# A change to a kernel

A Trainium2 kernel in raw Bass. Each change is traced through the code before it is run; then its result is given, and at the end why.

## The inputs

From the reference program:

~~~python
kernel_name = 'mk_vit_tower_d1_tok_img4096_r4_1325e6'
~~~

The reference program's inputs, by name, type and shape:

~~~text
x: float32 [16, 128, 64, 2]
L0_tok_log_dt: float32 [128, 2]
L0_tok_Lambda: float32 [64, 2]
L0_attn_weight: float32 [1024, 1024]
L0_attn_mask: int32 [1024, 1024]
L0_ffn_W_base: float32 [1024, 1024]
L0_ffn_b_base: float32 [1024]
L0_ffn_W_router: float32 [8, 1024]
L0_ffn_b_router: float32 [8]
L0_ffn_lora_A: float32 [8, 1024, 16]
L0_ffn_lora_B: float32 [8, 16, 1024]
~~~

## The kernel

This version passes the check below. Parts that the changes do not touch are left out, as marked.

~~~python
import concourse.bass as bass
from concourse import mybir
from contextlib import ExitStack
C, H, N, L = 16, 128, 64, 1024
E, R = 8, 16
P = 128
HT = P // C
TILES = H // HT
KC = L // P
HALF = 512
NA, NB1, NB0 = 8, 8, 16
NM = NA + NB0 + NB1
SA, SB0, SB1 = slice(0, NA), slice(NA, NA + NB0), slice(NA + NB0, NM)
CAT = E * R + E
NWT = L // P
LN_EPS, REC_EPS = 1e-5, 1e-7
K_ID, K_BLK, K_MUL, K_OFF, K_COL = 0, P, 2 * P, 2 * P + NM, 2 * P + 2 * NM
COL_G, COL_H, COL_S, COL_NS, COL_BX, COL_BY, COL_HALF, COL_BQ, COL_EPS = range(9)
K_ALL = K_COL + 9
ROUND = 12582912.0
TWO_PI = 6.28318500518798828125
INV_TWO_PI = 0.15915494309189535
LOG2E, LN2_HI, LN2_LO = 1.4426950408889634, 0.693359375, -2.12194440054690583e-4
DT_STEPS = 14
ROUNDS = (slice(0, 2 * HT), slice(2 * HT, H))
ARG_STEPS, Q_NORM, Q_STEPS = 2, 10, 12
# ... lines 27 to 43 left out
def build_vit_tower(nc, x, log_dt, lam, w_attn, mask, w_base, b_base, w_router, b_router, lora_a, lora_b,
                    consts, out):
    F, FR, I32, BF = mybir.dt.float32, mybir.dt.float32r, mybir.dt.int32, mybir.dt.bfloat16
    ALU, ACT, AX = mybir.AluOpType, mybir.ActivationFunctionType, mybir.AxisListType
    with ExitStack() as ctx:
        def sb(name, shape, dt=F):
            return ctx.enter_context(nc.sbuf_tensor(name, shape, dt))
        def sb_twice(raw_name, raw_shape, raw_dt, name, shape):
            with nc.sbuf_tensor(raw_name, raw_shape, raw_dt) as raw:
                pass
            return raw, sb(name, shape, FR)
        def ps(name, shape):
            return ctx.enter_context(nc.psum_tensor(name, shape, F))
        def sem(name):
            return ctx.enter_context(nc.semaphore(name))
# ... lines 59 to 66 left out
        bias_r = sb("bias_r", [P, E])
# ... lines 68 to 95 left out
        st1, st2 = sb("st1", [P, 8]), sb("st2", [P, 2, 8])
# ... lines 97 to 100 left out
        mask_sum = sb("mask_sum", [P, NWT, L // 32])
        acc_a = ps("acc_a", [P, L])
        acc_b = ps("acc_b", [P, L])
        turnp = ps("turnp", [P, L])
        small = ps("small", [P, HALF])
        xps = ps("xps", [P, HALF])
        consts_in, ldt_in, lam_in, bias_in, lora_in, lorb_in, rt_in, x_in = (sem(n) for n in (
            "consts_in", "ldt_in", "lam_in", "bias_in", "lora_in", "lorb_in", "rt_in", "x_in"))
        wa_in = [sem(f"wa_in{j}") for j in range(NWT)]
        wb_in = [sem(f"wb_in{j}") for j in range(NWT)]
        mask_in = [sem(f"mask_in{j}") for j in range(NWT)]
        out_stored = [sem("out_stored0"), sem("out_stored1")]
        dt_step, dt_t, turn_step, arg_step, arg_a, arg_f = (sem(n) for n in (
            "dt_step", "dt_t", "turn_step", "arg_step", "arg_a", "arg_f"))
# ... lines 115 to 131 left out
        h2t_ready, h2t_hi, h2t_lo, cat_ready, gate_chain, hw_ready = (sem(n) for n in (
            "h2t_ready", "h2t_hi", "h2t_lo", "cat_ready", "gate_chain", "hw_ready"))
# ... lines 134 to 137 left out
        def col(i):
            return kst[:, K_COL + i:K_COL + i + 1]
# ... lines 140 to 145 left out
        cat_raw = wr_raw[:, :, 1, :]
        slot = [b[:, 2 * H * i:2 * H * (i + 1)].rearrange("p (s h) -> p s h", s=2)
                for b in (lb_raw, bias) for i in range(4)]
        def block_bank(j):
            bank = acc_a[:, HALF:L] if j % 2 else acc_a[:, 0:HALF] if j < NWT // 2 else small
            return bank[:, 0:L // 32]
        BY_POOL = (6,)
        CENTRE_LAST = 2
        HK = KC // 2
        def raw_half(i):
            return wa_raw[:, i // 2, (i % 2) * HALF:(i % 2 + 1) * HALF]
        def half_bank(i):
            return acc_b[:, (i % 2) * HALF:(i % 2 + 1) * HALF]
# ... lines 159 to 166 left out
        LOOP = range(2, TILES - 4)
        def steps(eng, step):
            with eng.Fori(0, len(LOOP) // 2) as i:
                for u in range(2):
                    step(i * 2 + (LOOP.start + u), (LOOP.start + u) % 2)
            for t in range(LOOP.stop, TILES):
                step(t, t % 2)
# ... lines 174 to 180 left out
        def real(t):
            return not isinstance(t, int) or 0 <= t < TILES
# ... lines 183 to 188 left out
        def x1_of(t):
            return (x2_hi, x2_lo) if at(t, 0) else (x1_hi, x1_lo)
        block = ctx.enter_context(nc.Block())
        @block.sync
        def _(sp):
            def load_x(t):
                if later(t, 1):
                    sp.wait_ge(x_twice, t)
                sp.dma_start(xn[:, :, :].rearrange("p n r -> p (n r)"), x_v[t]).then_inc(x_in, 16)
            sp.dma_start(ldt[:, :], log_dt).then_inc(ldt_in, 16)
            for j in range(NWT):
                sp.dma_start(mask_rows[j], mask[j * P:(j + 1) * P, :]).then_inc(mask_in[j], 16)
                sp.dma_start(wa_rows[j], w_attn[j * P:(j + 1) * P, :]).then_inc(wa_in[j], 16)
            load_x(1)
            for j in range(NWT):
                sp.dma_start(wb_rows[j], w_base[j * P:(j + 1) * P, :]).then_inc(wb_in[j], 16)
            for k in range(KC):
                sp.dma_start(cat_raw[:, k, 0:E * R].rearrange("p (e r) -> p e r", e=E), lora_v[k]).then_inc(lora_in, 16)
            load_x(2)
            sp.dma_start(bias_r[:, :], b_router.partition_broadcast(P)).then_inc(bias_in, 16)
            sp.wait_ge(q_ready, len(ROUNDS))
            sp.dma_start(lb_raw[:, :], lora_b.rearrange("e r l -> (e r) l")).then_inc(lorb_in, 16)
            sp.dma_start(bias[:, :], b_base.partition_broadcast(P)).then_inc(bias_in, 16)
            load_x(3)
            load_x(4)
            def store(t, par, cols=slice(0, L)):
                sp.dma_start(out_v[t][:, :, cols], h2[par][:, cols]).then_inc(out_stored[par], 16)
            sp.wait_ge(out_ready, 1)
            store(0, 0)
            def step(t, par):
                if real(t + 3):
                    load_x(t + 3)
                sp.wait_ge(out_ready, t)
                store(t - 1, 1 - par)
            steps(sp, step)
            for n in range(2):
                sp.wait_ge(out_ready, TILES + n)
                store(TILES - 1, 1, slice(n * HALF, (n + 1) * HALF))
            sp.wait_ge(out_stored[0], 8 * TILES)
            sp.wait_ge(out_stored[1], 8 * TILES + 16)
        @block.tensor
        def _(pe):
            def block_sums(j):
                pe.wait_ge(mask_summed, j + 1)
                if j >= 2:
                    pe.wait_ge(wa_masked, j - 1)
                pe.matmul(block_bank(j), kst[:, K_BLK:K_BLK + P], mask_sum[:, j, :],
                          start=True, stop=True).then_inc(blk_ready, 1)
            def dt_transposes():
                pe.wait_ge(consts_in, 16)
                pe.wait_ge(dt_step, DT_STEPS)
                for r in range(2):
                    mm = pe.transpose(small[:, r * P:(r + 1) * P], dt_p[:, r:r + 1].to_broadcast([P, P]), ident)
                mm.then_inc(dt_t, 1)
            def wa_transposes(j):
                if j < CENTRE_LAST:
                    pe.wait_ge(wa_centred, j + 1)
                else:
                    pe.wait_ge(wa_centred_last, j + 1 - CENTRE_LAST)
                for i in (2 * j, 2 * j + 1):
                    if i >= 2:
                        pe.wait_ge(wa_high, i - 1)
                        if (i - 2) // 2 in BY_POOL:
                            pe.wait_ge(wa_copied, raws(i - 1))
                        else:
                            pe.wait_ge(wa_low_direct, i - 1 - raws(i - 1))
                    for k in range(HK):
                        c = (i % 2 * HK + k) * P
                        mm = pe.transpose(half_bank(i)[:, k * P:(k + 1) * P], wa_rows[j][:, c:c + P], ident)
                    mm.then_inc(wa_t, 1)
            def wa_rows_ready(n):
                pe.wait_ge(wa_high, 2 * n)
                pe.wait_ge(wa_low, raws(2 * n) // 2)
                pe.wait_ge(wa_low_direct, 2 * n - raws(2 * n))
            def wb_half(i):
                j = i // 2
                if i >= 2:
                    pe.wait_ge(wb_high, i - 1)
                    pe.wait_ge(wb_low, i - 1)
                else:
                    pe.wait_ge(wa_high, 2 * NWT)
                    pe.wait_ge(wa_copied, raws(2 * NWT))
                    pe.wait_ge(wa_low_direct, 2 * NWT - raws(2 * NWT))
                pe.wait_ge(wb_in[j], 16)
                for k in range(HK):
                    c = (i % 2 * HK + k) * P
                    mm = pe.transpose(half_bank(i)[:, k * P:(k + 1) * P], wb_rows[j][:, c:c + P], ident)
                mm.then_inc(wb_t, 1)
            def x_transposes(t):
                pe.wait_ge(x_twice, t + 1)
                if later(t, 1):
                    pe.wait_ge(v_ready, t)
                for r in range(2):
                    mm = pe.transpose(xps[:, r * P:(r + 1) * P], xd[:, r, :, :].rearrange("p d n -> p (d n)"), ident)
                mm.then_inc(w_ready, 1)
            def k_transposed(t):
                pe.wait_ge(v_ready, t + 1)
                pe.wait_ge(b_ready, t + 1)
                for h in range(HT):
                    mm = pe.matmul(turnp[:, h * P:(h + 1) * P], b_sb[:, h, :, :].rearrange("p x y -> p (x y)"),
                                   v_sb[:, h, :, :].rearrange("p a c -> p (a c)"), start=True, stop=True)
                mm.then_inc(kt_ready, 1)
            def k_rows(t):
                pe.wait_ge(kt_hi, t + 1)
                pe.wait_ge(kt_copied, t + 1)
                for k in range(KC):
                    mm = pe.transpose(turnp[:, k * P:(k + 1) * P], kt_full[:, k, :], ident)
                mm.then_inc(h1_ready, 1)
            def h2_transposes(t, par):
                pe.wait_ge(h2_centred, t + 1)
                for k in range(KC):
                    mm = pe.transpose(turnp[:, k * P:(k + 1) * P], h2[par][:, k * P:(k + 1) * P], ident)
                mm.then_inc(h2t_ready, 1)
# ... lines 302 to 306 left out
            def product(acc, hi, lo, w_hi, w_lo, k, first, last, halves=(0, 1)):
# ... lines 308 to 310 left out
                return mm
            def first_attention(n, chunks, beside=None):
                for k in chunks:
                    mm = product(acc_a, x2_hi[:, k, :], x2_lo[:, k, :], wa_hi, wa_lo, k, k == 0, k == KC - 1, (n,))
                    if n == 1 and k == KC - 1:
                        mm.then_inc(attn_ready, 1)
                    if beside is not None and k in beside:
                        wb_half(beside[k])
            def lora_router(t):
                x_hi, x_lo = x2_of(t)
                for k in range(KC):
                    pe.matmul(small[:, 0:2 * CAT], x_hi[:, k, :], wr[:, k, :, :].rearrange("p s n -> p (s n)"),
                              start=k == 0, stop=False)
                    mm = pe.matmul(small[:, 0:CAT], x_lo[:, k, :], wr[:, k, 0, :], start=False, stop=k == KC - 1)
                mm.then_inc(cat_ready, 1)
            def gated_transpose(t):
                pe.wait_ge(hw_ready, t + 1)
                pe.transpose(small[:, 0:P], hw_sb[:, :, :].rearrange("p e r -> p (e r)"), ident).then_inc(hwt_ready, 1)
            def base(t, k, halves=(0, 1)):
                x_hi, x_lo = x2_of(t)
                product(acc_b, x_hi[:, k, :], x_lo[:, k, :], wb_hi, wb_lo, k, k == 0, False, halves)
            def experts(halves=(0, 1)):
                product(acc_b, hw_hi[:, :], hw_lo[:, :], lb_hi, lb_lo, None, False, True, halves).then_inc(ffn_ready, 1)
            def attention(t, k):
                mm = product(acc_a, x1_hi[:, k, :], x1_lo[:, k, :], wa_hi, wa_lo, k, k == 0, k == KC - 1)
                if k == KC - 1:
                    mm.then_inc(attn_ready, 1)
# ... lines 338 to 355 left out
                        h2_transposes(t, par)
                    if k == KC - 2:
                        gated_transpose(t - 1)
                    base(t - 1, k)
                pe.wait_ge(hwt_lo, t)
                experts()
            dt_transposes()
            x_transposes(0)
            block_sums(0)
            block_sums(1)
            block_sums(2)
            wa_transposes(0)
            k_transposed(0)
            wa_transposes(1)
            block_sums(3)
            wa_transposes(2)
            k_rows(0)
            block_sums(4)
            wa_transposes(3)
            block_sums(5)
            x_transposes(1)
            block_sums(6)
            wa_transposes(4)
            pe.wait_ge(kt_lo, 1)
            wa_rows_ready(NWT // 2)
            first_attention(0, range(0, 3))
            block_sums(7)
            wa_transposes(5)
            first_attention(0, range(3, 6))
            wa_transposes(6)
            first_attention(0, range(6, KC))
            wa_transposes(7)
            pe.wait_ge(rt_in, 16)
            pe.transpose(small[:, HALF - rt_rows:HALF], rt_stage, ident[0:rt_rows, 0:rt_rows]).then_inc(rt_t, 1)
            pe.wait_ge(h1_copied, 1)
            k_transposed(1)
            x_transposes(2)
            wa_rows_ready(NWT)
            first_attention(1, range(KC), {1: 0, 2: 1, 4: 2, 6: 3})
            k_rows(1)
            wb_half(4)
            wb_half(5)
            pe.wait_ge(h2_ready, 1)
            pe.wait_ge(kt_lo, 2)
            half = {0: 6, 1: 7, 2: 8, 3: 9, 4: 10, 5: 11, 6: 12, 7: 13}
            for k in range(KC):
                attention(1, k)
                if k == KC // 2:
                    pe.wait_ge(h1_copied, 2)
                    h2_transposes(0, 0)
                wb_half(half[k])
            wb_half(14)
            wb_half(15)
            pe.wait_ge(h2t_lo, 1)
            k_transposed(2)
            pe.wait_ge(cat_lo, 1)
            lora_router(0)
            pe.wait_ge(wb_high, 2 * NWT)
            pe.wait_ge(wb_low, 2 * NWT)
            for k in range(KC):
                if k == 2:
                    x_transposes(3)
                if k == KC // 2:
                    k_rows(2)
                if k == KC - 2:
                    gated_transpose(0)
                base(0, k)
            pe.wait_ge(lorb_lo, 1)
            pe.wait_ge(hwt_lo, 1)
            experts()
            steps(pe, step)
            pe.wait_ge(h2t_lo, TILES)
            pe.wait_ge(hwt_lo, TILES - 1)
            lora_router(TILES - 1)
# ... lines 430 to 441 left out
        def _(act):
            def q_tanh(r):
                hs = ROUNDS[r]
                act.wait_ge(arg_a, r + 1)
                act.activation(slot[5][:, :, hs], slot[1][:, :, hs], ACT.Tanh, scale=0.5).then_inc(tanh_done, 1)
            def q_sines(r):
                hs = ROUNDS[r]
                act.wait_ge(arg_f, r + 1)
                act.activation(slot[6][:, :, hs], slot[2][:, :, hs], ACT.Sin, scale=TWO_PI)
                act.activation(slot[7][:, :, hs], slot[2][:, :, hs], ACT.Sin, scale=TWO_PI / 2).then_inc(half_sines, 1)
            def wa_centre(j):
                act.wait_ge(wa_masked, j + 1)
                act.activation(wa_neg[:, j:j + 1], wa_sum[:, j:j + 1], ACT.Copy, scale=-1.0 / L).then_inc(wa_mean, 1)
                act.wait_ge(wa_mean, j + 1)
                act.activation(wa_rows[j], wa_rows[j], ACT.Identity, bias=wa_neg[:, j:j + 1]).then_inc(wa_centred, 1)
            def wa_copies(j):
                for i in (2 * j, 2 * j + 1):
                    act.wait_ge(wa_t, i + 1)
                    act.activation(half_of(wa_hi, i), half_bank(i), ACT.Copy).then_inc(wa_high, 1)
                    if j in BY_POOL:
                        act.activation(raw_half(i), half_bank(i), ACT.Copy).then_inc(wa_copied, 1)
            def wb_highs(i):
                act.wait_ge(wb_t, i + 1)
                if i == 0:
                    act.wait_ge(mask_summed, NWT)
                act.activation(half_of(wb_hi, i), half_bank(i), ACT.Copy).then_inc(wb_high, 1)
            def x_rows_twice(t):
                act.wait_ge(x_in, t * 16 + 16)
                if later(t, 1):
                    act.wait_ge(w_ready, t)
                for r in range(2):
                    op = act.activation(xd[:, r, :, :], xn[:, :, r].unsqueeze(1).to_broadcast([P, 2, N]), ACT.Copy)
                op.then_inc(x_twice, 1)
            def exponentials(t):
                act.wait_ge(tab_exponent, t + 1)
                if later(t, 1):
                    act.wait_ge(b_ready, t)
                act.activation(er_t[:, :, :], er_t[:, :, :], ACT.Exp).then_inc(tab_exp, 1)
            def sines(t):
                act.wait_ge(tab_phase, t + 1)
                g_a, g_b0 = g_t[:, :, 0:NA], g_t[:, :, NA:NA + NB0]
                h_a, h_b0 = h_t[:, :, 0:NA], h_t[:, :, NA:NA + NB0]
                act.activation(xy[:, 0], g_a, ACT.Sin, scale=-TWO_PI, bias=col(COL_BX))
                act.activation(xy[:, 1], h_a, ACT.Sin, scale=col(COL_S), bias=col(COL_BY))
                act.activation(pp[:, 0], a_t[:, :, :], ACT.Sin, scale=-TWO_PI, bias=col(COL_HALF))
                act.activation(pp[:, 1], u_t[:, :, SB1], ACT.Sin, scale=col(COL_S))
                act.activation(qq[:, 0], g_b0, ACT.Sin, scale=col(COL_S), bias=col(COL_BX))
                act.activation(qq[:, 1], h_b0, ACT.Sin, scale=col(COL_NS), bias=col(COL_BQ))\
                    .then_inc(tab_sin, 1)
            def exp_and_sin(t):
                exponentials(t)
                sines(t)
            def k_high(t):
                by_head = turnp[:, :].rearrange("p (h a c) -> p h a c", h=HT, a=NA)
                act.wait_ge(kt_ready, t + 1)
                act.activation(kt_full.rearrange("p a (h c) -> p h a c", c=C), by_head, ACT.Copy).then_inc(kt_copied, 1)
                if later(t, 2):
                    act.wait_ge(attn_ready, t)
                act.activation(x1_of(t)[0][:, :, :].rearrange("p a (h c) -> p h a c", c=C), by_head, ACT.Copy)\
                    .then_inc(kt_hi, 1)
            def h2_deviation(t, par):
                s = st2[:, par, :]
                act.wait_ge(h2_ready, t + 1)
                act.activation(s[:, 1:2], s[:, 0:1], ACT.Copy, scale=-1.0 / L).then_inc(h2_mean, 1)
                act.wait_ge(h2_mean, t + 1)
                act.activation(h2[par][:, :], h2[par][:, :], ACT.Identity, bias=s[:, 1:2]).then_inc(h2_centred, 1)
                act.wait_ge(h2_centred, t + 1)
                act.activation(junk[:, :], h2[par][:, :], ACT.Square, accum_out=s[:, 2:3]).then_inc(h2_square, 1)
                act.wait_ge(h2_square, t + 1)
                act.activation(s[:, 3:4], s[:, 2:3], ACT.Sqrt, scale=1.0 / L, bias=col(COL_EPS)).then_inc(h2_dev, 1)
            def k_copy(t):
                act.wait_ge(h1_ready, t + 1)
                if later(t, 1):
                    act.wait_ge(h2_ready, t)
                act.activation(h1[:, :], turnp[:, :], ACT.Copy, accum_out=st1[:, 0:1]).then_inc(h1_copied, 1)
            def k_deviation(t):
                act.wait_ge(h1_copied, t + 1)
                act.activation(st1[:, 1:2], st1[:, 0:1], ACT.Copy, scale=-1.0 / L).then_inc(h1_stat, 1)
                act.wait_ge(h1_stat, t * 2 + 1)
                act.activation(junk[:, :], h1[:, :], ACT.Square, bias=st1[:, 1:2], accum_out=st1[:, 2:3]).then_inc(h1_stat, 1)
                act.wait_ge(h1_stat, t * 2 + 2)
                act.activation(st1[:, 3:4], st1[:, 2:3], ACT.Sqrt, scale=1.0 / L, bias=col(COL_EPS)).then_inc(h1_dev, 1)
            def h2_high(t):
                act.wait_ge(h2t_ready, t + 1)
                act.activation(x2_of(t)[0][:, :, :].rearrange("p k n -> p (k n)"), turnp[:, :], ACT.Copy)\
                    .then_inc(h2t_hi, 1)
            def gated_high(t):
                act.wait_ge(hwt_ready, t + 1)
                act.activation(hw_hi[:, :], small[:, 0:P], ACT.Copy).then_inc(hwt_hi, 1)
            def step(t, par):
                act.wait_ge(ffn_ready, t - 1)
                h2_high(t - 1)
                if real(t + 2):
                    x_rows_twice(t + 2)
                    exp_and_sin(t + 2)
                if real(t + 1):
                    k_high(t + 1)
                h2_deviation(t, par)
                if real(t + 1):
                    k_copy(t + 1)
                    k_deviation(t + 1)
                gated_high(t - 1)
            act.dma_start(kst[:, :], consts).then_inc(consts_in, 16)
            act.dma_start(lam_sb[0:N, :], lam).then_inc(lam_in, 16)
            act.dma_start(lam_sb[N:P, :], lam).then_inc(lam_in, 16)
            act.dma_start(xn[:, :, :].rearrange("p n r -> p (n r)"), x_v[0]).then_inc(x_in, 16)
            act.dma_start(rt_stage, w_router.rearrange("e (k p) -> (e k) p", p=P)).then_inc(rt_in, 16)
            act.wait_ge(consts_in, 16)
            act.activation(junk[:, 0:1], col(COL_EPS), ACT.Exp)
            x_rows_twice(0)
            q_tanh(0)
            exponentials(0)
            q_sines(0)
            sines(0)
            wa_centre(0)
            wa_copies(0)
            wa_centre(1)
            k_high(0)
            wa_copies(1)
            wa_copies(2)
            k_copy(0)
            wa_copies(3)
            x_rows_twice(1)
            q_tanh(1)
            exponentials(1)
            q_sines(1)
            sines(1)
            wa_copies(4)
            wa_copies(5)
            k_deviation(0)
            wa_copies(6)
            wa_copies(7)
            x_rows_twice(2)
            wb_highs(0)
            wb_highs(1)
            k_high(1)
            wb_highs(2)
            wb_highs(3)
            exponentials(2)
            sines(2)
            wb_highs(4)
            wb_highs(5)
            k_copy(1)
            h2_deviation(0, 0)
            wb_highs(6)
            k_deviation(1)
            for i in range(7, 11):
                wb_highs(i)
            h2_high(0)
            for i in range(11, 16):
                wb_highs(i)
            act.wait_ge(lora_in, 16 * KC)
            act.wait_ge(rt_copied, 1)
            act.activation(wr[:, :, 0, :], cat_raw, ACT.Copy).then_inc(cat_hi, 1)
            k_high(2)
            h2_deviation(1, 1)
            act.wait_ge(lorb_in, 16)
            act.activation(lb_hi[:, :], lb_raw[:, :], ACT.Copy).then_inc(lorb_hi, 1)
            x_rows_twice(3)
            exp_and_sin(3)
            k_copy(2)
            k_deviation(2)
            gated_high(0)
            steps(act, step)
            act.wait_ge(attn_ready, TILES)
            h2_high(TILES - 1)
            gated_high(TILES - 1)
        @block.gpsimd
        def _(pool):
            def parameters(r):
# ... lines 612 to 657 left out
                pool.tensor_tensor(qi[:, hs], b0, m1, ALU.mult).then_inc(q_ready, 1)
            def table_b(t):
                pool.wait_ge(b_chain, t * 3 + 1)
                if t > 0:
                    pool.wait_ge(h1_ready, t)
                    pool.wait_ge(kt_lo, t)
                pool.tensor_tensor(whole(b_sb), *b_factors(0), ALU.mult).then_inc(b_chain, 1)
                pool.tensor_tensor(b_terms(h2[1]), *b_factors(1), ALU.mult).then_inc(b_chain, 1)
                pool.wait_ge(b_chain, t * 3 + 3)
                pool.tensor_tensor(whole(b_sb), whole(b_sb), b_terms(h2[1]), ALU.add).then_inc(b_ready, 1)
            def wa_centre(j):
                pool.wait_ge(wa_masked, j + 1)
                pool.tensor_scalar(wa_neg[:, j:j + 1], wa_sum[:, j:j + 1], -1.0 / L, 0.0, ALU.mult, ALU.add)\
                    .then_inc(wa_mean_last, 1)
                pool.wait_ge(wa_mean_last, j + 1 - CENTRE_LAST)
                pool.tensor_scalar(wa_rows[j], wa_rows[j], 1.0, wa_neg[:, j:j + 1], ALU.mult, ALU.add)\
                    .then_inc(wa_centred_last, 1)
            def wa_lows(j):
                pool.wait_ge(wa_copied, raws(2 * j + 2))
                pool.tensor_tensor(wa_lo[:, j], wa_rows[j].rearrange("p (k n) -> p k n", n=P), wa_hi[:, j].bitcast(F),
                                   ALU.subtract).then_inc(wa_low, 1)
            parameters(0)
            table_b(0)
            wa_centre(2)
            wa_centre(3)
            wa_centre(4)
            wa_centre(5)
            wa_centre(6)
            wa_centre(7)
            table_b(1)
            wa_lows(6)
            parameters(1)
            table_b(2)
            pool.wait_ge(cat_hi, 1)
            pool.tensor_tensor(wr[:, :, 1, :], cat_raw, wr[:, :, 0, :].bitcast(F), ALU.subtract).then_inc(cat_lo, 1)
            pool.wait_ge(lorb_hi, 1)
            pool.tensor_tensor(lb_lo[:, :], lb_raw[:, :], lb_hi[:, :].bitcast(F), ALU.subtract).then_inc(lorb_lo, 1)
            def add_bias(t, par):
                pool.wait_ge(h2t_ready, t + 1)
                pool.wait_ge(h2_dev, t + 1)
                pool.tensor_tensor(h2[par][:, :], h2[par][:, :], st2[:, par, 1:2].to_broadcast([P, L]), ALU.subtract)\
                    .then_inc(mean_added, 1)
                pool.wait_ge(mean_added, t + 1)
                pool.tensor_tensor(h2[par][:, :], h2[par][:, :], bias[:, :], ALU.add).then_inc(bias_added, 1)
            def step(t, par):
                add_bias(t - 1, 1 - par)
            pool.wait_ge(bias_in, 32)
            add_bias(0, 0)
            steps(pool, step)
            add_bias(TILES - 1, 1)
        @block.vector
        def _(dve):
            def chained(s, base):
# ... lines 711 to 716 left out
            def dt_exponential():
                link = chained(dt_step, 0)
                x_, k_, r_, p_, w_ = (b[:, :] for b in (ldt, dt_k, dt_r, dt_p, dt_w))
                dve.wait_ge(ldt_in, 16)
                link(dve.tensor_scalar(k_, x_, LOG2E, ROUND, ALU.mult, ALU.add))
                link(dve.tensor_scalar(k_, k_, ROUND, None, ALU.subtract))
# ... lines 723 to 730 left out
            def signs():
                dve.wait_ge(lam_in, 32)
                dve.tensor_scalar(gt[:, :], lam_sb[:, 0:1], 0.0, None, ALU.is_gt).then_inc(turn_step, 1)
                dve.wait_ge(turn_step, 1)
                dve.tensor_scalar(neg_gt[:, :], gt[:, :], -1.0, None, ALU.mult)
                dve.tensor_scalar(flip[:, :], gt[:, :], -2.0, 1.0, ALU.mult, ALU.add).then_inc(turn_step, 1)
                dve.wait_ge(consts_in, 16)
                dve.wait_ge(turn_step, 2)
                dve.scalar_tensor_tensor(mul[:, :], kst[:, K_OFF:K_OFF + NM], neg_gt[:, 0:1], kst[:, K_MUL:K_MUL + NM],
                                         ALU.mult, ALU.add)
            def dec_and_turn():
# ... lines 742 to 746 left out
                dve.wait_ge(turn_step, 4)
            def q_arguments(r):
                link = chained(arg_step, r * ARG_STEPS)
                hs = ROUNDS[r]
                a_, f_, k_ = slot[1], slot[2], slot[3]
                dve.tensor_scalar(a_[:, 0, hs], dec[:, hs], flip[:, 0:1], None, ALU.mult)
                dve.tensor_scalar(a_[:, 1, hs], dec[:, hs], flip[:, 0:1], float(L), ALU.mult, ALU.mult).then_inc(arg_a, 1)
                dve.tensor_scalar(f_[:, 0, hs], turn[:, hs], flip[:, 0:1], None, ALU.mult)
                link(dve.tensor_scalar(f_[:, 1, hs], turn[:, hs], flip[:, 0:1], float(L), ALU.mult, ALU.mult))
                link(dve.tensor_scalar(k_[:, :, hs], f_[:, :, hs], ROUND, -ROUND, ALU.add, ALU.add))
                dve.tensor_tensor(f_[:, :, hs], f_[:, :, hs], k_[:, :, hs], ALU.subtract).then_inc(arg_f, 1)
            def reciprocal_of_tanh(r):
                hs = ROUNDS[r]
                dve.wait_ge(tanh_done, r + 1)
                dve.wait_ge(arg_f, r + 1)
                dve.tensor_scalar(slot[3][:, :, hs], slot[5][:, :, hs], -0.5, 0.5, ALU.mult, ALU.add).then_inc(tanh_step, 1)
                dve.wait_ge(tanh_step, r + 1)
                dve.reciprocal(slot[3][:, :, hs], slot[3][:, :, hs]).then_inc(tanh_reciprocal, 1)
            def reciprocal_of_norm(r):
                dve.wait_ge(qstep, r * Q_STEPS + Q_NORM)
                dve.reciprocal(slot[1][:, 1, ROUNDS[r]], slot[1][:, 0, ROUNDS[r]]).then_inc(norm_reciprocal, 1)
            def mask_sums(j):
                dve.wait_ge(mask_in[j], 16)
                dve.tensor_reduce(mask_sum[:, j, :], mask_rows[j].rearrange("p (k b) -> p k b", b=32), AX.X, ALU.add)\
                    .then_inc(mask_summed, 1)
            def wa_mask(j):
                dve.wait_ge(blk_ready, j + 1)
                dve.wait_ge(wa_in[j], 16)
                blocks = block_bank(j).unsqueeze(2).to_broadcast([P, L // 32, 32])
                rows = wa_rows[j].rearrange("p (k b) -> p k b", b=32)
                dve.scalar_tensor_tensor(rows, blocks, 0.0, rows, ALU.is_gt, ALU.mult, accum_out=wa_sum[:, j:j + 1])\
                    .then_inc(wa_masked, 1)
            def wa_lows(j):
                for i in (2 * j, 2 * j + 1):
                    dve.wait_ge(wa_high, i + 1)
                    dve.tensor_tensor(half_of(wa_lo, i), half_bank(i), half_of(wa_hi, i).bitcast(F), ALU.subtract)\
                        .then_inc(wa_low_direct, 1)
            def wb_lows(i):
                dve.wait_ge(wb_high, i + 1)
                dve.wait_ge(wb_t, i + 1)
                dve.tensor_tensor(half_of(wb_lo, i), half_bank(i), half_of(wb_hi, i).bitcast(F), ALU.subtract)\
                    .then_inc(wb_low, 1)
# ... lines 789 to 792 left out
            def phases(t):
                link = chained(tab_chain, t * 3)
                heads = bass.ds(t * HT, HT)
                m = mul[:, :].unsqueeze(1).to_broadcast([P, HT, NM])
                dve.tensor_tensor(er_t[:, :, :], over_j(dec[:, heads], NM), m, ALU.mult).then_inc(tab_exponent, 1)
                link(dve.tensor_tensor(u_t[:, :, :], over_j(turn[:, heads], NM), m, ALU.mult))
                link(dve.tensor_scalar(k_t, u_t[:, :, :], ROUND, -ROUND, ALU.add, ALU.add))
                link(dve.tensor_tensor(u_t[:, :, :], u_t[:, :, :], k_t, ALU.subtract))
                ab = u_t[:, :, 0:NA + NB0]
                dve.scalar_tensor_tensor(g_t, ab, col(COL_G), ab, ALU.mult, ALU.max)
                dve.scalar_tensor_tensor(h_t, ab, col(COL_H), ab, ALU.mult, ALU.max)
                dve.scalar_tensor_tensor(a_t[:, :, :], u_t[:, :, SB1], -1.0, u_t[:, :, SB1], ALU.mult, ALU.max)\
                    .then_inc(tab_phase, 1)
            def table_v(t):
                heads = bass.ds(t * HT, HT)
                def q(v):
                    return v[:, heads].unsqueeze(1).unsqueeze(3).to_broadcast([P, 2, HT, NA])
                def w(r):
                    rows = xps[:, r * P:(r + 1) * P].rearrange("p (h c) -> p h c", c=C)
                    return rows.unsqueeze(2).to_broadcast([P, HT, NA, C])
                def u(i):
                    return u12[:, i].unsqueeze(3).to_broadcast([P, HT, NA, C])
                tmp4 = tmp[:, :].rearrange("p (h a c) -> p h a c", h=HT, a=NA)
                dve.wait_ge(tab_sin, t + 1)
                if not later(t, 3):
                    dve.wait_ge(q_ready, 1 if t < 2 else 2)
                dve.tensor_tensor(whole(xy), whole(xy), decay(SA, NA), ALU.mult).then_inc(v_chain, 1)
                dve.wait_ge(v_chain, t * 4 + 1)
                dve.tensor_tensor(whole(t1), whole(xy), q(qr), ALU.mult)
                dve.tensor_tensor(whole(t2), whole(xy), q(qi), ALU.mult).then_inc(v_chain, 1)
                dve.wait_ge(v_chain, t * 4 + 2)
                dve.tensor_tensor(u12[:, 0], t1[:, 0], t2[:, 1], ALU.add)
                dve.tensor_tensor(u12[:, 1], t1[:, 1], t2[:, 0], ALU.subtract).then_inc(v_chain, 1)
                dve.wait_ge(w_ready, t + 1)
                if later(t, 1):
                    dve.wait_ge(kt_ready, t)
                    dve.wait_ge(b_ready, t)
                dve.wait_ge(v_chain, t * 4 + 3)
                dve.tensor_tensor(whole(v_sb), w(0), u(0), ALU.mult)
                dve.tensor_tensor(tmp4, w(1), u(1), ALU.mult).then_inc(v_chain, 1)
                dve.wait_ge(v_chain, t * 4 + 4)
                dve.tensor_tensor(whole(v_sb), whole(v_sb), tmp4, ALU.add).then_inc(v_ready, 1)
            def decay_b(t):
                dve.wait_ge(tab_sin, t + 1)
                dve.tensor_tensor(whole(pp), whole(pp), decay(SB1, NB1), ALU.mult)
                dve.tensor_tensor(whole(qq), whole(qq), decay(SB0, NB0), ALU.mult).then_inc(b_chain, 1)
            def table_b(t):
                decay_b(t)
                dve.wait_ge(h1_ready, t)
                dve.wait_ge(kt_lo, t)
                dve.wait_ge(v_ready, t + 1)
                dve.wait_ge(b_chain, t * 3 + 1)
                dve.tensor_tensor(whole(b_sb), *b_factors(0), ALU.mult)
                dve.tensor_tensor(b_terms(tmp), *b_factors(1), ALU.mult).then_inc(b_chain, 2)
                dve.wait_ge(b_chain, t * 3 + 3)
                dve.tensor_tensor(whole(b_sb), whole(b_sb), b_terms(tmp), ALU.add).then_inc(b_ready, 1)
            def k_low(t):
                dve.wait_ge(kt_copied, t + 1)
                dve.wait_ge(kt_hi, t + 1)
                hi, lo = x1_of(t)
                if at(t, 2):
                    dve.wait_ge(attn_ready, t)
                dve.tensor_tensor(lo[:, :, :], kt_full, hi[:, :, :].bitcast(F), ALU.subtract).then_inc(kt_lo, 1)
# ... lines 856 to 865 left out
            def attention_residual(t, par):
                dve.wait_ge(attn_ready, t + 1)
                dve.wait_ge(rs1_chain, t * 4 + 4)
                dve.scalar_tensor_tensor(h2[par][:, :], acc_a[:, :], st1[:, 4:5], h1[:, :], ALU.mult, ALU.add,
                                         accum_out=st2[:, par, 0:1]).then_inc(h2_ready, 1)
            def gates(t, par):
                link = chained(gate_chain, t * 9)
                z, cnt, tot, inv, cand, w = (gs[:, i, :] for i in range(6))
                z_j = z.unsqueeze(1).to_broadcast([P, E, E])
                z_i = z.unsqueeze(2).to_broadcast([P, E, E])
                dve.wait_ge(cat_ready, t + 1)
                dve.wait_ge(rs2_chain, t * 4 + 4)
                link(dve.tensor_copy(cat[:, :], small[:, CAT:2 * CAT]))
                link(dve.tensor_tensor(cat[:, :], small[:, 0:CAT], cat[:, :], ALU.add))
                link(dve.scalar_tensor_tensor(z, cat[:, E * R:CAT], st2[:, par, 4:5], bias_r[:, :], ALU.mult, ALU.add))
                link(dve.tensor_tensor(gate[:, 0], z_j, z_i, ALU.is_ge))
                dve.tensor_reduce(cnt, gate[:, 0], AX.X, ALU.add)
                link(dve.tensor_tensor(gate[:, 1], gate[:, 0], z_j, ALU.mult))
                dve.reciprocal(inv, cnt)
                link(dve.tensor_reduce(tot, gate[:, 1], AX.X, ALU.add))
                link(dve.scalar_tensor_tensor(cand, tot, -1.0, inv, ALU.add, ALU.mult))
                link(dve.tensor_reduce(tau[:, :], cand, AX.X, ALU.max))
                link(dve.tensor_scalar(w, z, tau[:, 0:1], 0.0, ALU.subtract, ALU.max))
                dve.tensor_tensor(hw_sb[:, :, :], cat[:, 0:E * R].rearrange("p (e r) -> p e r", e=E),
                                  w.unsqueeze(2).to_broadcast([P, E, R]), ALU.mult).then_inc(hw_ready, 1)
            def h2_low(t):
                dve.wait_ge(h2t_hi, t + 1)
                hi, lo = x2_of(t)
                dve.tensor_tensor(lo[:, :, :].rearrange("p k n -> p (k n)"), turnp[:, :],
                                  hi[:, :, :].bitcast(F).rearrange("p k n -> p (k n)"), ALU.subtract)\
                    .then_inc(h2t_lo, 1)
            def gated_low(t):
                dve.wait_ge(hwt_hi, t + 1)
                dve.tensor_tensor(hw_lo[:, :], small[:, 0:P], hw_hi[:, :].bitcast(F), ALU.subtract).then_inc(hwt_lo, 1)
            def result(t, par, cols=slice(0, L)):
                dve.wait_ge(bias_added, t + 1)
                h = h2[par][:, cols]
                dve.scalar_tensor_tensor(h, acc_b[:, cols], st2[:, par, 4:5], h, ALU.mult, ALU.add).then_inc(out_ready, 1)
            def h1_reciprocal(t):
                reciprocal_deviation(st1, h1_dev, rs1_chain, t)
            def h2_reciprocal(t, par):
                reciprocal_deviation(st2[:, par, :], h2_dev, rs2_chain, t)
            def step(t, par):
# ... lines 909 to 923 left out
                if at(t, TILES - 1):
                    h2_low(t)
                dve.wait_ge(ffn_ready, t)
                result(t - 1, 1 - par)
            dt_exponential()
            signs()
            dec_and_turn()
            q_arguments(0)
            phases(0)
            reciprocal_of_tanh(0)
            mask_sums(0)
            mask_sums(1)
            wa_mask(0)
            mask_sums(2)
            decay_b(0)
            wa_mask(1)
            reciprocal_of_norm(0)
            table_v(0)
            wa_lows(0)
            mask_sums(3)
            wa_mask(2)
            mask_sums(4)
            wa_mask(3)
            q_arguments(1)
            k_low(0)
            wa_lows(1)
            phases(1)
            wa_lows(2)
            mask_sums(5)
            wa_mask(4)
            mask_sums(6)
            wa_lows(3)
            wa_mask(5)
            reciprocal_of_tanh(1)
            mask_sums(7)
            wa_mask(6)
            wa_lows(4)
            wa_mask(7)
            wa_lows(5)
            decay_b(1)
            table_v(1)
            wa_lows(7)
            h1_reciprocal(0)
            dve.wait_ge(rt_t, 1)
            dve.tensor_copy(cat_raw[:, :, E * R:CAT],
                            small[:, HALF - rt_rows:HALF].rearrange("p (e k) -> p k e", e=E)).then_inc(rt_copied, 1)
            wb_lows(0)
            wb_lows(1)
            k_low(1)
            phases(2)
            wb_lows(2)
            wb_lows(3)
            attention_residual(0, 0)
            wb_lows(4)
            wb_lows(5)
            decay_b(2)
            h1_reciprocal(1)
            reciprocal_of_norm(1)
            for i in range(6, 10):
                wb_lows(i)
            table_v(2)
            wb_lows(10)
            h2_low(0)
            for i in range(11, 2 * NWT):
                wb_lows(i)
            dve.wait_ge(b_ready, 3)
            attention_residual(1, 1)
            phases(3)
            dve.wait_ge(bias_in, 32)
            h2_reciprocal(0, 0)
            k_low(2)
            gates(0, 0)
            table_v(3)
            gated_low(0)
            dve.wait_ge(ffn_ready, 1)
            result(0, 0)
            steps(dve, step)
            h2_reciprocal(TILES - 1, 1)
            gates(TILES - 1, 1)
            gated_low(TILES - 1)
# ... lines 1004 to 1006 left out
_INS = ['x', 'L0_tok_log_dt', 'L0_tok_Lambda', 'L0_attn_weight', 'L0_attn_mask', 'L0_ffn_W_base', 'L0_ffn_b_base',
        'L0_ffn_W_router', 'L0_ffn_b_router', 'L0_ffn_lora_A', 'L0_ffn_lora_B']
def kernel(**inputs):
# ... lines 1010 to 1018 left out
    for name, a in arrays.items():
        args.append(nc.dram_tensor(name, a.shape, _mybir.dt.from_np(a.dtype), kind="ExternalInput").ap())
    out = nc.dram_tensor("out", (C, H, L), _mybir.dt.float32, kind="ExternalOutput").ap()
# ... lines 1022 to 1024 left out
~~~

## The check

Each version is built for the chip and then run in the instruction-level simulator with its race detector on. The run must end, and the outputs must be finite and agree with the reference within bounds. A version can fail by a data race, a semaphore race, a deadlock, NaN or inf, wrong values, a read of memory that it has not written, or a refusal by the build. The simulator fills memory that was never written with NaN and refuses most reads of bytes that still belong to an earlier tile.

## Change 1, to the kernel above

~~~diff
--- before.py
+++ after.py
@@ -104,8 +104,8 @@
         turnp = ps("turnp", [P, L])
         small = ps("small", [P, HALF])
         xps = ps("xps", [P, HALF])
-        consts_in, ldt_in, lam_in, bias_in, lora_in, lorb_in, rt_in, x_in = (sem(n) for n in (
-            "consts_in", "ldt_in", "lam_in", "bias_in", "lora_in", "lorb_in", "rt_in", "x_in"))
+        consts_in, ldt_in, lam_in, bias_in, biasr_in, lora_in, lorb_in, rt_in, x_in = (sem(n) for n in (
+            "consts_in", "ldt_in", "lam_in", "bias_in", "biasr_in", "lora_in", "lorb_in", "rt_in", "x_in"))
         wa_in = [sem(f"wa_in{j}") for j in range(NWT)]
         wb_in = [sem(f"wb_in{j}") for j in range(NWT)]
         mask_in = [sem(f"mask_in{j}") for j in range(NWT)]
@@ -149,7 +149,7 @@
         def block_bank(j):
             bank = acc_a[:, HALF:L] if j % 2 else acc_a[:, 0:HALF] if j < NWT // 2 else small
             return bank[:, 0:L // 32]
-        BY_POOL = (6,)
+        BY_POOL = (1, 3, 4, 6)
         CENTRE_LAST = 2
         HK = KC // 2
         def raw_half(i):
@@ -205,7 +205,7 @@
             for k in range(KC):
                 sp.dma_start(cat_raw[:, k, 0:E * R].rearrange("p (e r) -> p e r", e=E), lora_v[k]).then_inc(lora_in, 16)
             load_x(2)
-            sp.dma_start(bias_r[:, :], b_router.partition_broadcast(P)).then_inc(bias_in, 16)
+            sp.dma_start(bias_r[:, :], b_router.partition_broadcast(P)).then_inc(biasr_in, 16)
             sp.wait_ge(q_ready, len(ROUNDS))
             sp.dma_start(lb_raw[:, :], lora_b.rearrange("e r l -> (e r) l")).then_inc(lorb_in, 16)
             sp.dma_start(bias[:, :], b_base.partition_broadcast(P)).then_inc(bias_in, 16)
@@ -359,67 +359,69 @@
                     base(t - 1, k)
                 pe.wait_ge(hwt_lo, t)
                 experts()
+            block_sums(0)
             dt_transposes()
             x_transposes(0)
-            block_sums(0)
+            wa_transposes(0)
             block_sums(1)
             block_sums(2)
-            wa_transposes(0)
+            block_sums(3)
+            wa_transposes(1)
+            block_sums(4)
+            wa_transposes(2)
+            block_sums(5)
+            wa_transposes(3)
+            wa_transposes(4)
             k_transposed(0)
-            wa_transposes(1)
-            block_sums(3)
-            wa_transposes(2)
+            block_sums(6)
+            x_transposes(1)
             k_rows(0)
-            block_sums(4)
-            wa_transposes(3)
-            block_sums(5)
-            x_transposes(1)
-            block_sums(6)
-            wa_transposes(4)
+            wa_transposes(5)
+            block_sums(7)
             pe.wait_ge(kt_lo, 1)
             wa_rows_ready(NWT // 2)
             first_attention(0, range(0, 3))
-            block_sums(7)
-            wa_transposes(5)
+            wa_transposes(6)
             first_attention(0, range(3, 6))
-            wa_transposes(6)
+            wa_transposes(7)
             first_attention(0, range(6, KC))
-            wa_transposes(7)
             pe.wait_ge(rt_in, 16)
             pe.transpose(small[:, HALF - rt_rows:HALF], rt_stage, ident[0:rt_rows, 0:rt_rows]).then_inc(rt_t, 1)
+            wb_half(0)
             pe.wait_ge(h1_copied, 1)
             k_transposed(1)
+            wb_half(1)
+            wa_rows_ready(NWT)
+            first_attention(1, range(KC), {1: 2, 3: 3, 4: 4, 5: 5, 6: 6, 7: 7})
             x_transposes(2)
-            wa_rows_ready(NWT)
-            first_attention(1, range(KC), {1: 0, 2: 1, 4: 2, 6: 3})
+            wb_half(8)
             k_rows(1)
-            wb_half(4)
-            wb_half(5)
             pe.wait_ge(h2_ready, 1)
             pe.wait_ge(kt_lo, 2)
-            half = {0: 6, 1: 7, 2: 8, 3: 9, 4: 10, 5: 11, 6: 12, 7: 13}
+            half = {1: 9, 3: 10, 4: 11, 5: 12, 6: 13}
             for k in range(KC):
                 attention(1, k)
                 if k == KC // 2:
                     pe.wait_ge(h1_copied, 2)
                     h2_transposes(0, 0)
-                wb_half(half[k])
+                if k in half:
+                    wb_half(half[k])
             wb_half(14)
             wb_half(15)
             pe.wait_ge(h2t_lo, 1)
-            k_transposed(2)
             pe.wait_ge(cat_lo, 1)
             lora_router(0)
             pe.wait_ge(wb_high, 2 * NWT)
             pe.wait_ge(wb_low, 2 * NWT)
             for k in range(KC):
                 if k == 2:
+                    k_transposed(2)
+                if k == KC // 2:
                     x_transposes(3)
-                if k == KC // 2:
-                    k_rows(2)
                 if k == KC - 2:
                     gated_transpose(0)
                 base(0, k)
+            k_rows(2)
             pe.wait_ge(lorb_lo, 1)
             pe.wait_ge(hwt_lo, 1)
             experts()
@@ -499,12 +501,14 @@
                     act.wait_ge(attn_ready, t)
                 act.activation(x1_of(t)[0][:, :, :].rearrange("p a (h c) -> p h a c", c=C), by_head, ACT.Copy)\
                     .then_inc(kt_hi, 1)
-            def h2_deviation(t, par):
+            def h2_centre(t, par):
                 s = st2[:, par, :]
                 act.wait_ge(h2_ready, t + 1)
                 act.activation(s[:, 1:2], s[:, 0:1], ACT.Copy, scale=-1.0 / L).then_inc(h2_mean, 1)
                 act.wait_ge(h2_mean, t + 1)
                 act.activation(h2[par][:, :], h2[par][:, :], ACT.Identity, bias=s[:, 1:2]).then_inc(h2_centred, 1)
+            def h2_deviation(t, par):
+                s = st2[:, par, :]
                 act.wait_ge(h2_centred, t + 1)
                 act.activation(junk[:, :], h2[par][:, :], ACT.Square, accum_out=s[:, 2:3]).then_inc(h2_square, 1)
                 act.wait_ge(h2_square, t + 1)
@@ -536,6 +540,7 @@
                     exp_and_sin(t + 2)
                 if real(t + 1):
                     k_high(t + 1)
+                h2_centre(t, par)
                 h2_deviation(t, par)
                 if real(t + 1):
                     k_copy(t + 1)
@@ -549,59 +554,64 @@
             act.wait_ge(consts_in, 16)
             act.activation(junk[:, 0:1], col(COL_EPS), ACT.Exp)
             x_rows_twice(0)
+            wa_centre(0)
+            wa_copies(0)
             q_tanh(0)
             exponentials(0)
             q_sines(0)
             sines(0)
-            wa_centre(0)
-            wa_copies(0)
             wa_centre(1)
-            k_high(0)
             wa_copies(1)
             wa_copies(2)
-            k_copy(0)
+            x_rows_twice(1)
             wa_copies(3)
-            x_rows_twice(1)
+            wa_copies(4)
             q_tanh(1)
+            k_high(0)
             exponentials(1)
             q_sines(1)
             sines(1)
-            wa_copies(4)
+            k_copy(0)
             wa_copies(5)
-            k_deviation(0)
             wa_copies(6)
             wa_copies(7)
+            k_deviation(0)
+            wb_highs(0)
             x_rows_twice(2)
-            wb_highs(0)
             wb_highs(1)
             k_high(1)
             wb_highs(2)
             wb_highs(3)
+            wb_highs(4)
             exponentials(2)
+            for i in range(5, 9):
+                wb_highs(i)
             sines(2)
-            wb_highs(4)
-            wb_highs(5)
+            wb_highs(9)
+            h2_centre(0, 0)
             k_copy(1)
-            h2_deviation(0, 0)
-            wb_highs(6)
-            k_deviation(1)
-            for i in range(7, 11):
-                wb_highs(i)
-            h2_high(0)
-            for i in range(11, 16):
-                wb_highs(i)
             act.wait_ge(lora_in, 16 * KC)
             act.wait_ge(rt_copied, 1)
             act.activation(wr[:, :, 0, :], cat_raw, ACT.Copy).then_inc(cat_hi, 1)
-            k_high(2)
-            h2_deviation(1, 1)
+            wb_highs(10)
+            wb_highs(11)
+            k_deviation(1)
+            h2_high(0)
+            wb_highs(12)
+            wb_highs(13)
+            h2_deviation(0, 0)
+            wb_highs(14)
+            wb_highs(15)
             act.wait_ge(lorb_in, 16)
             act.activation(lb_hi[:, :], lb_raw[:, :], ACT.Copy).then_inc(lorb_hi, 1)
             x_rows_twice(3)
-            exp_and_sin(3)
+            k_high(2)
+            gated_high(0)
+            h2_centre(1, 1)
             k_copy(2)
             k_deviation(2)
-            gated_high(0)
+            h2_deviation(1, 1)
+            exp_and_sin(3)
             steps(act, step)
             act.wait_ge(attn_ready, TILES)
             h2_high(TILES - 1)
@@ -677,19 +687,22 @@
                 pool.tensor_tensor(wa_lo[:, j], wa_rows[j].rearrange("p (k n) -> p k n", n=P), wa_hi[:, j].bitcast(F),
                                    ALU.subtract).then_inc(wa_low, 1)
             parameters(0)
-            table_b(0)
             wa_centre(2)
             wa_centre(3)
             wa_centre(4)
+            table_b(0)
+            wa_lows(1)
+            wa_lows(3)
             wa_centre(5)
+            wa_lows(4)
             wa_centre(6)
             wa_centre(7)
             table_b(1)
             wa_lows(6)
             parameters(1)
-            table_b(2)
             pool.wait_ge(cat_hi, 1)
             pool.tensor_tensor(wr[:, :, 1, :], cat_raw, wr[:, :, 0, :].bitcast(F), ALU.subtract).then_inc(cat_lo, 1)
+            table_b(2)
             pool.wait_ge(lorb_hi, 1)
             pool.tensor_tensor(lb_lo[:, :], lb_raw[:, :], lb_hi[:, :].bitcast(F), ALU.subtract).then_inc(lorb_lo, 1)
             def add_bias(t, par):
@@ -701,7 +714,7 @@
                 pool.tensor_tensor(h2[par][:, :], h2[par][:, :], bias[:, :], ALU.add).then_inc(bias_added, 1)
             def step(t, par):
                 add_bias(t - 1, 1 - par)
-            pool.wait_ge(bias_in, 32)
+            pool.wait_ge(bias_in, 16)
             add_bias(0, 0)
             steps(pool, step)
             add_bias(TILES - 1, 1)
@@ -927,74 +940,74 @@
                 result(t - 1, 1 - par)
             dt_exponential()
             signs()
+            mask_sums(0)
             dec_and_turn()
+            wa_mask(0)
+            mask_sums(1)
             q_arguments(0)
             phases(0)
             reciprocal_of_tanh(0)
-            mask_sums(0)
-            mask_sums(1)
-            wa_mask(0)
             mask_sums(2)
-            decay_b(0)
             wa_mask(1)
-            reciprocal_of_norm(0)
-            table_v(0)
+            mask_sums(3)
             wa_lows(0)
-            mask_sums(3)
             wa_mask(2)
             mask_sums(4)
             wa_mask(3)
-            q_arguments(1)
-            k_low(0)
-            wa_lows(1)
-            phases(1)
-            wa_lows(2)
+            reciprocal_of_norm(0)
             mask_sums(5)
             wa_mask(4)
+            decay_b(0)
+            wa_lows(2)
+            table_v(0)
             mask_sums(6)
-            wa_lows(3)
+            q_arguments(1)
             wa_mask(5)
-            reciprocal_of_tanh(1)
+            phases(1)
             mask_sums(7)
             wa_mask(6)
-            wa_lows(4)
+            k_low(0)
             wa_mask(7)
             wa_lows(5)
             decay_b(1)
             table_v(1)
             wa_lows(7)
+            reciprocal_of_tanh(1)
+            wb_lows(0)
+            phases(2)
+            wb_lows(1)
+            wb_lows(2)
             h1_reciprocal(0)
+            wb_lows(3)
+            wb_lows(4)
             dve.wait_ge(rt_t, 1)
             dve.tensor_copy(cat_raw[:, :, E * R:CAT],
                             small[:, HALF - rt_rows:HALF].rearrange("p (e k) -> p k e", e=E)).then_inc(rt_copied, 1)
-            wb_lows(0)
-            wb_lows(1)
             k_low(1)
-            phases(2)
-            wb_lows(2)
-            wb_lows(3)
+            wb_lows(5)
+            wb_lows(6)
             attention_residual(0, 0)
-            wb_lows(4)
-            wb_lows(5)
-            decay_b(2)
-            h1_reciprocal(1)
+            wb_lows(7)
+            wb_lows(8)
             reciprocal_of_norm(1)
-            for i in range(6, 10):
-                wb_lows(i)
+            wb_lows(9)
             table_v(2)
             wb_lows(10)
+            wb_lows(11)
+            decay_b(2)
             h2_low(0)
-            for i in range(11, 2 * NWT):
+            for i in range(12, 2 * NWT):
                 wb_lows(i)
+            h2_reciprocal(0, 0)
+            h1_reciprocal(1)
+            dve.wait_ge(biasr_in, 16)
+            gates(0, 0)
             dve.wait_ge(b_ready, 3)
             attention_residual(1, 1)
+            k_low(2)
+            gated_low(0)
             phases(3)
-            dve.wait_ge(bias_in, 32)
-            h2_reciprocal(0, 0)
-            k_low(2)
-            gates(0, 0)
             table_v(3)
-            gated_low(0)
             dve.wait_ge(ffn_ready, 1)
             result(0, 0)
             steps(dve, step)
~~~

### Trace

1. Hunks, in order.
   - A new semaphore `biasr_in`.
   - `BY_POOL` goes from (6,) to (1,3,4,6). This moves raw copies, `wa_copied`, `wa_low` and `wa_low_direct`.
   - The `bias_r` DMA increments `biasr_in`.
   - The PE prologue is reordered: `block_sums(0)` comes first, `wb_half(0)` and `wb_half(1)` precede `wa_rows_ready(NWT)`, and `k_transposed(2)`, `x_transposes(3)` and `k_rows(2)` move. Banks are acc_a, acc_b, turnp, small and xps.
   - `h2_deviation` is split into `h2_centre` and `h2_deviation`.
   - The ACT prologue is reordered.
   - Pool gains `wa_lows(1)`, `wa_lows(3)` and `wa_lows(4)`, moves `table_b(0)` and `table_b(2)`, and waits `bias_in` 16.
   - The DVE prologue is reordered, drops `wa_lows(1)`, `wa_lows(3)` and `wa_lows(4)`, and waits `biasr_in` 16.

2. Does `block_sums(0)` read `kst` before its load? The PE wait on `consts_in` now comes later. Its own wait is `mask_summed` 1. On DVE `mask_sums(0)` follows `signs()`, which holds `dve.wait_ge(consts_in, 16)`. The increment therefore carries the order.

3. Bias semaphores. `bias_in` now gets only 16, from `b_base`, and Pool waits 16. The `bias_r` reader is `gates(0, 0)`, behind `biasr_in` 16. `result` does not read `bias`. No printed wait for 32 remains.

4. `BY_POOL` counts. `raws` is left out; its uses fit a count of halves below n that go by Pool.
   - raws(3)=1, raws(5)=2, raws(7)=3, raws(8)=4, raws(9)=5, raws(10)=6, raws(13)=7, raws(16)=8.
   - `wa_rows_ready(4)` wants high 8, low 2, direct 4. Pool rows 1 and 3 give 2, and DVE rows 0 and 2 give 4.
   - `wa_rows_ready(8)` wants 16, 4, 8. Pool 1,3,4,6 and DVE 0,2,5,7 give them.
   - Each engine visits its rows in ascending order, so counts name the right rows.

5. Is an acc_b bank reused too soon? Half 4 reuses half 2's bank and waits `wa_high` 3 and `wa_copied` 1, which is the raw copy of half 2. Half 6 waits direct 5-2=3, the first half of row 2. Half 12 waits 11-6=5, the first half of row 5. DVE reads a bank only after `wa_high`, so ACT and DVE do not read one bank together.

6. Does `raw_half` destroy rows still to be transposed? The even half writes columns 0..511 after `wa_t`, and the odd transpose reads 512..1023. Row 6 already indexes `wa_raw`, so rows 1, 3 and 4 are in bounds. Pool waits raws(2j+2), which covers both halves.

7. Start-up progress.
   - PE `wa_transposes(0)` needs `wa_centred` 1. ACT reaches `wa_centre(0)` at once, and DVE runs `wa_mask(0)` after block sum 0.
   - `block_sums(1)` needs `mask_summed` 2, which follows. `block_sums(2)` needs 3, behind `reciprocal_of_tanh(0)`. That needs `q_tanh(0)`, behind `wa_copies(0)`, which PE has fed.
   - DVE `wa_mask(3)` needs block sum 3 (sums 4, masked 2), met. `reciprocal_of_norm(0)` needs Pool `parameters(0)`, first on Pool. Its waits are left out.
   - `wa_mask(4)` needs block sum 4 after `wa_transposes(1)`, whose direct counts 1 and 2 come from `wa_lows(0)`, issued earlier.
   - `wa_lows(2)` needs Pool `wa_centre(2)`, masked 3, met.

8. Middle.
   - `wa_mask(6)` waits block sum 6, behind `k_transposed(0)`. That needs `v_ready` 1 (`table_v(0)` is earlier on DVE) and `b_ready` 1 (Pool `table_b(0)` after `wa_centre(4)`, masked 5, met).
   - `k_low(0)` needs ACT `k_high(0)`, after `wa_copies(4)`, met.
   - `wa_mask(7)` needs block sum 7, behind `wa_transposes(5)`. Pool's `wa_centre(5)` needs masked 6 and copies raws(8)=4, met.
   - `wa_transposes(6)` needs `wa_lows(5)` and `wa_centre(6)`, masked 7. Both are reachable.

9. The wb chain.
   - `wb_half(1)` waits behind `k_transposed(1)`, which needs `b_ready` 2. Pool `table_b(1)` has `kt_lo` 1, `h1_ready` 1 and `b_chain` 4. DVE issued `decay_b(1)` and `table_v(1)` before `wb_lows(0)`.
   - `wb_half(7)` needs low 6, from `wb_lows(5)`, before `attention_residual(0, 0)`. `wb_half(8)` needs low 7, from `wb_lows(6)`, also before it. `attn_ready` 1 is issued before `wb_half(7)`.
   - `wb_half(9)` needs low 8, after `h2_ready` 1. At k=4 PE wants `h1_copied` 2; ACT reaches `k_copy(1)` after `wb_highs(9)`, whose half was issued at k=1.
   - `wb_half(12)` needs low 11. `h2_low(0)` needs ACT `h2_high(0)` after `wb_highs(11)`, fed at k=4. `wb_half(14)` needs low 13, from `wb_lows(12)` after that. No cycle.

10. Tail.
   - `k_transposed(2)` at k=2 needs `b_ready` 3. Pool `table_b(2)` follows the `cat_lo` subtraction, whose `cat_hi` ACT gives after `k_copy(1)`; `decay_b(2)` is before `h2_low(0)`.
   - `x_transposes(3)` needs `x_twice` 4, before `k_high(2)` on ACT. `gated_transpose(0)` needs `gates(0, 0)`, fed by `h2_dev` 1, issued before `wb_highs(14)`.
   - `gated_low(0)` follows `k_low(2)`, fed by `k_high(2)`. `k_rows(2)` needs `kt_hi` 3. Then `experts` runs. `table_v(3)` needs `sines(3)`, which needs `phases(3)`, earlier on DVE.

11. Is turnp safe? Its writers are k 0, rows 0, k 1, rows 1, h2 0, k 2, rows 2. The gates are `kt_hi` 1, `h1_copied` 1, `kt_hi` 2, `h1_copied` 2, `h2t_lo` 1, `kt_hi` 3. All remain.

12. Could `small` and acc_a collide? Block sum 4 follows `mask_summed` 5, after `dec_and_turn`; block 6 waits masked 5. `lora_router(0)` waits `cat_lo`, behind `rt_copied`. Half 1 of acc_a is rewritten only after `wa_rows_ready(8)`, past mask 7.

13. `b_chain` has two incrementing engines. `decay_b(t)` waits `tab_sin`, and ACT's `exponentials(t)` waits `b_ready` t, before `sines(t)` each time. Values stay 3t+1, 3t+3. `h2[1]` as Pool scratch is still protected by `dve.wait_ge(b_ready, 3)` before `attention_residual(1, 1)`.

14. The split centre. `h2_deviation(0, 0)` waits `h2_centred` 1. Pool `add_bias` waits `h2t_ready` and `h2_dev`, so it cannot alter h2 under the square. `junk` is rewritten only past `h1_stat` or `h2_square` waits. `st1` of tile 1 is held by `h2_ready` 1 in `k_copy(1)`.

15. Early `wb_half(0)` and `wb_half(1)` skip the `wa_low` wait. If `wb_lo` shares bytes with `wa_raw`, could `wb_lows` overwrite a row Pool still reads? The allocation lines are left out. With matching rows, halves 0 and 1 touch row 0, which is not Pool's, and `wb_half(2)` follows `wa_rows_ready(NWT)`. `k_high(1)` into `x1_hi` follows `b_ready` 2, which Pool gives after `wa_lows` 1, 3 and 4. No printed line shows a conflict.

16. No printed line leads to a fault. The riskiest access is `wb_lows(0)` and `wb_lows(1)` writing `wb_lo` while Pool may still read row 6. What closes it is `wa_rows_ready(NWT)` before half 2, together with row 0 being DVE's; the residual doubt is the unseen layout. The forecast is a pass.

Verdict before the run: it passes the check (chance of passing: 84 in 100).

### Result

The version passed the check.

## Why change 1 passed

A near version failed with a data race:

~~~text
RaceCondition: Single-core race (core 0)
READ(bias_r) without proper synchronization with prior op WRITE(bias_r) that updates bias_in to 16, but this READ only waited on bias_in >= 0. The prior op is SDMA packets on HWDGE queue of SP (qSPDynamicHW) engines 0,1,2,3,4,5,6,7,8,9,10,11,12,13,14,15 (#35 on engine 0).
Prior Instruction I-89 :  SP DMACopy out=[dt.float32@bias_r_set:[[8, 128], [1, 8]]] in=[dt.float32@in_L0_ffn_b_router_set:[[0, 128], [1, 8]]] queue=qSPDynamicHW mode=Copy oob_is_err=True cce_op=AluOpType.bypass single_packet=False ant_dge_precooked=True  update:S[bias_in]+=16
[cut]
~~~

From that version to this one (the hunks that bear on the fault; one other is left out):

~~~diff
--- before.py
+++ after.py
@@ -105,6 +105,6 @@
         small = ps("small", [P, HALF])
         xps = ps("xps", [P, HALF])
-        consts_in, ldt_in, lam_in, bias_in, lora_in, lorb_in, rt_in, x_in = (sem(n) for n in (
-            "consts_in", "ldt_in", "lam_in", "bias_in", "lora_in", "lorb_in", "rt_in", "x_in"))
+        consts_in, ldt_in, lam_in, bias_in, biasr_in, lora_in, lorb_in, rt_in, x_in = (sem(n) for n in (
+            "consts_in", "ldt_in", "lam_in", "bias_in", "biasr_in", "lora_in", "lorb_in", "rt_in", "x_in"))
         wa_in = [sem(f"wa_in{j}") for j in range(NWT)]
         wb_in = [sem(f"wb_in{j}") for j in range(NWT)]
@@ -206,5 +206,5 @@
                 sp.dma_start(cat_raw[:, k, 0:E * R].rearrange("p (e r) -> p e r", e=E), lora_v[k]).then_inc(lora_in, 16)
             load_x(2)
-            sp.dma_start(bias_r[:, :], b_router.partition_broadcast(P)).then_inc(bias_in, 16)
+            sp.dma_start(bias_r[:, :], b_router.partition_broadcast(P)).then_inc(biasr_in, 16)
             sp.wait_ge(q_ready, len(ROUNDS))
             sp.dma_start(lb_raw[:, :], lora_b.rearrange("e r l -> (e r) l")).then_inc(lorb_in, 16)
@@ -715,5 +715,5 @@
             def step(t, par):
                 add_bias(t - 1, 1 - par)
-            pool.wait_ge(bias_in, 32)
+            pool.wait_ge(bias_in, 16)
             add_bias(0, 0)
             steps(pool, step)
@@ -1001,12 +1001,12 @@
             h2_reciprocal(0, 0)
             h1_reciprocal(1)
+            dve.wait_ge(biasr_in, 16)
             gates(0, 0)
+            dve.wait_ge(b_ready, 3)
+            attention_residual(1, 1)
             k_low(2)
             gated_low(0)
-            dve.wait_ge(b_ready, 3)
-            attention_residual(1, 1)
             phases(3)
             table_v(3)
-            dve.wait_ge(bias_in, 32)
             dve.wait_ge(ffn_ready, 1)
             result(0, 0)
~~~

`gates(0, 0)` adds `bias_r[:, :]` to the router scores. Change 1 moves it ahead of `attention_residual(1, 1)` and `phases(3)`, and the old `dve.wait_ge(bias_in, 32)` goes. The order now comes from the dedicated `biasr_in`: the `b_router` DMA increments it by 16, and `dve.wait_ge(biasr_in, 16)` stands just before `gates(0, 0)`.

The near version kept both bias DMAs on `bias_in`, and its DVE stream waited for 32 only after `gates(0, 0)`, before `result(0, 0)`. Its message names that read: `READ(bias_r)` "only waited on bias_in >= 0" after the SP DMACopy of `b_router`. The before kernel was covered by the wait for 32 ahead of `gates(0, 0)`.

With `bias_in` now raised by the `b_base` load alone, Pool's 16 means that load has fully landed. The Trainium skill's DMA page supplies the rule: only the full increment shows landed data, and two DMAs in flight on one semaphore can fill each other's count.

The last hunk also moves `attention_residual(1, 1)` ahead of `k_low(2)` and `gated_low(0)` on DVE. The message does not concern that move, and the near version's ACT order is not printed, so nothing shown tells whether it mattered.

On a chip. No chip run of this version is shown, and a pass in the simulator leaves that open.

The trace in hindsight. The forecast was right. Step 3 decided it, placing the `bias_r` read behind `biasr_in` 16. Step 10 traced the tail order, which the race message does not concern.

Step 3 has one overbroad phrase, "No printed wait for 32 remains": `dve.wait_ge(lam_in, 32)` remains; only the `bias_in` waits for 32 are gone. The counts of steps 4, 5 and 9 recount correctly.

Step 4 rests on the unseen `raws`, step 7 on `parameters`, step 12 partly on `dec_and_turn`, and steps 6 and 15 on the unseen row and `wa_raw` layout. The pass settles step 15's overlap doubt for the simulator only. Step 16 ranked that guess as riskiest, above the `bias_r` read that actually failed nearby.

To carry over. When a prologue reorder moves a consumer of DMA-loaded data, check that the full-count wait for that load still precedes it on its engine, or stands on another engine ahead of an increment that the consumer's engine waits for first. When a shared DMA semaphore is split, recount every waiter against its remaining increments.
